# A change to a kernel

A Trainium2 kernel in Tile for eight cores. Each change is traced through the code before it is run; then its result is given, and at the end why.

## The inputs

From the reference program:

~~~python
kernel_name = 'mk_flamingo_gated_d1_seqx_r4_29505f'
~~~

The reference program's inputs, by name, type and shape, before any split over the cores:

~~~text
x: bfloat16 [8, 256, 512]
ctx_2048: bfloat16 [8, 256, 512]
g_xattn: bfloat16 [1]
g_ffn: bfloat16 [1]
L0_xattn_Wq: bfloat16 [256, 256]
L0_xattn_bq: bfloat16 [256]
L0_xattn_Wk: bfloat16 [256, 256]
L0_xattn_bk: bfloat16 [256]
L0_xattn_Wv: bfloat16 [256, 256]
L0_xattn_bv: bfloat16 [256]
L0_xattn_Wo: bfloat16 [256, 256]
L0_xattn_bo: bfloat16 [256]
L0_ffn_gate_w: bfloat16 [12, 512]
L0_ffn_w1: bfloat16 [12, 320, 512]
L0_ffn_w2: bfloat16 [12, 512, 320]
L0_ffn_w3: bfloat16 [12, 320, 512]
~~~

## The kernel

This version passes the check below. Lines that stand in the diff are not repeated here, as marked.

~~~python
# ... lines 1 to 5 stand in the diff
AF = mybir.ActivationFunctionType
ALU = mybir.AluOpType
PAIR = ("core_a", "core_b")
ALL = ("core_a", "core_b", "hbm")
CAP = 64
def input_shard_spec():
    return {
        "x": (ALL, None, None),
        "ctx_2048": (ALL, None, None),
        "L0_ffn_w1": (PAIR, None, "hbm"),
        "L0_ffn_w3": (PAIR, None, "hbm"),
        "L0_ffn_w2": (PAIR, "hbm", None),
    }
def kernel(tc, ins, outs):
    with tc.manual_schedule():
        body(tc, ins, outs)
def body(tc, ins, outs):
    nc = tc.nc
    pe, act, dve, pool, sp = nc.tensor, nc.scalar, nc.vector, nc.gpsimd, nc.sync
    from contextlib import ExitStack
    es = ExitStack()
    sb = es.enter_context(tc.sbuf_pool(name="sb", bufs=1))
    ps = es.enter_context(tc.psum_pool(name="ps", bufs=1))
    def T(shape, dt, name):
        return sb.tile(shape, dt, name=name)
    SA = ps.tile([128, 3, 512], f32, name="SA")
    SB = ps.tile([128, 3, 512], f32, name="SB")
    OB = ps.tile([128, 512], f32, name="OB")
    MB = ps.tile([128, 512], f32, name="MB")
    bank = [SA[:, 0, :], SA[:, 1, :], SA[:, 2, :], SB[:, 0, :], SB[:, 1, :], SB[:, 2, :], OB[:], MB[:]]
    hbank = [b.bitcast(bf16) for b in bank]
    ctx = T([128, 2, 512], bf16, "ctx")
    x = T([128, 2, 512], bf16, "x")
    Wk, Wq, Wv, Wo = [T([128, 2, 256], bf16, n) for n in ("Wk", "Wq", "Wv", "Wo")]
    rows = T([1, 3, 272], bf16, "rows")
    gts = T([128, 2], bf16, "gts")
    gate = T([12, 512], bf16, "gate")
    w1ab = T([128, 3, 2, 256], bf16, "w1ab")
    w3ab = T([128, 3, 2, 256], bf16, "w3ab")
    wc = T([128, 3, 256], bf16, "wc")
# ... lines 46 to 58 stand in the diff
        sp.dma_start(out=wc[0:64, j], in_=w1[j, 256:320, :])
# ... lines 60 to 93 stand in the diff
                pe.transpose(hbank[bk][:, cb * 256 + ob * 128:cb * 256 + ob * 128 + 128], src[:, ob, cb * 128:cb * 128 + 128], idn[:])
        return dst, hbank[bk][:, 0:512].rearrange("p (a b) -> p a b", a=2)
    Kt = [[T([128, 512], bf16, f"K{a}{p}") for p in range(2)] for a in range(2)]
    Qt = [[T([128, 512], bf16, f"Q{a}{p}") for p in range(2)] for a in range(2)]
    bqc = T([128, 4], f32, "bqc")
    xn1 = T([128, 2, 512], bf16, "xn1")
    def kproj(oc, p, bk, eng=None):
        o = 128 * oc + 16 * p
        for cb in range(2):
            pe.matmul(bank[bk], WkT[:, cb, o:o + 128], ctx[:, cb, :], start=(cb == 0), stop=(cb == 1))
        if eng is act:
            act.activation(Kt[oc][p][:], bank[bk], AF.Identity)
        else:
            dve.tensor_copy(Kt[oc][p][:], bank[bk])
    def qproj(oc, p, bk, eng=None):
        o = 128 * oc + 16 * p
        for cb in range(2):
            pe.matmul(bank[bk], WqT[:, cb, o:o + 128], xn1[:, cb, :], start=(cb == 0), stop=(cb == 1))
        c = oc * 2 + p
        if eng is act:
            act.activation(Qt[oc][p][:], bank[bk], AF.Identity, bias=bqc[:, c:c + 1])
        else:
# ... lines 116 to 139 stand in the diff
        for oc in range(2):
            for p in range(2):
                for sbp in range(2):
                    for i in range(4):
# ... lines 144 to 154 stand in the diff
                sblk = sbp * 2 + s
                pe.matmul(Sb[g % 2][:, u, s * 256:s * 256 + 256],
                          Kt[oc][p][32 * i:32 * i + 16, sblk * 128:sblk * 128 + 128],
# ... lines 158 to 193 stand in the diff
                    pe.matmul(bank[bk][:, s * 256:s * 256 + 256], ctx[:, cb, sblk * 128:sblk * 128 + 128], WvT[:, cb, :],
                              start=(cb == 0), stop=(cb == 1), skip_group_check=True)
            v = bank[bk].rearrange("p (s a q k) -> p s a q k", s=2, a=8, q=2)
            for q in range(2):
                dst = Vaug[:, hf * 2:hf * 2 + 2].rearrange("p s (a q) k -> p s a q k", q=2)[:, :, :, q, 16 * q:16 * q + 16]
                dve.tensor_copy(dst, v[:, :, :, q, :])
    mine = [T([128, 2048], bf16, f"mine{j}") for j in range(3)]
# ... lines 201 to 219 stand in the diff
    brow = T([1, 256], bf16, "brow")
# ... lines 221 to 232 stand in the diff
    def gate_prep():
# ... lines 234 to 373 stand in the diff
            for ob in range(2):
                pe.matmul(o, xn2[:, ob, hb * 128:hb * 128 + 128], P[j][:, ob].rearrange("p a b -> p (a b)"), start=(ob == 0), stop=(ob == 1), skip_group_check=True)
        for n, b in enumerate((b0, b1)):
            dst = XgT[j][:, 2 * n:2 * n + 2].rearrange("p a b c -> p (a b c)")
            if n == 0:
# ... lines 379 to 456 stand in the diff
~~~

## The check

Each version is built for the chip and then run in the instruction-level simulator with its race detector on. The run must end, and the outputs must be finite and agree with the reference within bounds. A version can fail by a data race, a semaphore race, a deadlock, NaN or inf, wrong values, a read of memory that it has not written, or a refusal by the build. The simulator fills memory that was never written with NaN and refuses most reads of bytes that still belong to an earlier tile. Tile gives a tile its slot at its first write; tiles of one tag take their slots in the order in which the code first writes them, while other ready work may be reordered; a deadlock over slots is found when the kernel is built. The race detector takes semaphore waits and drains, with what follows from them, as order. Queue order serves between TensorE's matmuls and transposes, except in the row-tile case below; on another engine it does not order a compute instruction's write after an earlier compute instruction's read, whatever the distance. It also counts as data races, when nothing orders them, two engines on one PSUM bank and 32-partition quadrant, reads included; two matmuls from different row tiles of one tiling mode into one bank and quadrant; and two Pool instructions in which different Q7 cores both read or both write the same 16 partitions, the cores being counted from each operand's start partition. A wait on an engine's compute instruction covers its earlier compute instructions. Most reads of SBUF or PSUM bytes last written under another tensor's name are refused, padding included.

## Change 1, to the kernel above

~~~diff
--- before.py
+++ after.py
@@ -1,5 +1,5 @@
 from concourse import mybir, bass
-from concourse.masks import make_identity
+from concourse.masks import make_identity, make_upper_triangular
 from concourse.libnrt import PhysicalAddress, logical_to_physical_core_id, get_dma_mask_from_physical
 bf16 = mybir.dt.bfloat16
 f32 = mybir.dt.float32
@@ -46,13 +46,13 @@
     w2r = T([128, 3, 2, 320], bf16, "w2r")
     def wsrc(n):
         return ins[n].rearrange("(a p) c -> p a c", p=128)
+    sp.dma_start(out=x[:], in_=ins["x"][0].rearrange("(a p) t -> p a t", p=128))
+    act.dma_start(out=Wk[:], in_=wsrc("L0_xattn_Wk"))
     sp.dma_start(out=ctx[:], in_=ins["ctx_2048"][0].rearrange("(a p) t -> p a t", p=128))
-    act.dma_start(out=x[:], in_=ins["x"][0].rearrange("(a p) t -> p a t", p=128))
-    sp.dma_start(out=Wk[:], in_=wsrc("L0_xattn_Wk"))
     act.dma_start(out=Wq[:], in_=wsrc("L0_xattn_Wq"))
+    sp.dma_start(out=rows[:, 0, 0:256], in_=ins["L0_xattn_bq"][:].unsqueeze(0))
     sp.dma_start(out=Wv[:], in_=wsrc("L0_xattn_Wv"))
     w1, w2, w3 = ins["L0_ffn_w1"], ins["L0_ffn_w2"], ins["L0_ffn_w3"]
-    sp.dma_start(out=rows[:, 0, 0:256], in_=ins["L0_xattn_bq"][:].unsqueeze(0))
     def wload(j):
         sp.dma_start(out=w1ab[:, j], in_=w1[j, 0:256, :].rearrange("(a p) h -> p a h", p=128))
         sp.dma_start(out=w3ab[:, j], in_=w3[j, 0:256, :].rearrange("(a p) h -> p a h", p=128))
@@ -60,34 +60,38 @@
         sp.dma_start(out=wc[64:128, j], in_=w3[j, 256:320, :])
         sp.dma_start(out=w2r[:, j], in_=w2[j].rearrange("(a p) f -> p a f", p=128))
     wload(0)
+    wload(1)
     sp.dma_start(out=gts[:, 0:1], in_=ins["g_xattn"][:].unsqueeze(0).broadcast_to([128, 1]))
     sp.dma_start(out=gts[:, 1:2], in_=ins["g_ffn"][:].unsqueeze(0).broadcast_to([128, 1]))
+    wload(2)
     sp.dma_start(out=rows[:, 1, 0:256], in_=ins["L0_xattn_bv"][:].unsqueeze(0))
     sp.dma_start(out=rows[:, 2, 0:256], in_=ins["L0_xattn_bo"][:].unsqueeze(0))
-    wload(1)
     sp.dma_start(out=Wo[:], in_=wsrc("L0_xattn_Wo"))
     for j in range(3):
         sp.dma_start(out=gate[4 * j:4 * j + 4, :], in_=ins["L0_ffn_gate_w"].rearrange("(k j) t -> j k t", j=3)[j])
-    wload(2)
+    ones = T([128, 512], bf16, "ones")
+    dve.memset(ones[:], 1.0)
     idn = T([128, 128], bf16, "idn")
     make_identity(nc, idn[:])
-    ones = T([128, 512], bf16, "ones")
-    dve.memset(ones[:], 1.0)
-    eps = T([128, 2], f32, "eps")
     mhalf = T([128, 2], f32, "mhalf")
-    dve.memset(mhalf[:], -0.5)
     WkT = T([128, 2, 272], bf16, "WkT")
     WqT = T([128, 2, 272], bf16, "WqT")
     WvT = T([128, 2, 256], bf16, "WvT")
-    dve.memset(rows[:, :, 256:272], 0.0)
+    oness = T([128, 2, 32], bf16, "oness")
+    Vaug = T([128, 4, 16, 32], bf16, "Vaug")
+    warm = T([128, 1], f32, "warm")
     dve.memset(WkT[:, :, 256:272], 0.0)
     dve.memset(WqT[:, :, 256:272], 0.0)
-    oness = T([128, 2, 32], bf16, "oness")
+    dve.memset(mhalf[:], -0.5)
+    dve.memset(rows[:, :, 256:272], 0.0)
     dve.memset(oness[:], 0.0)
     dve.memset(oness[:, 0, 0:16], 1.0)
     dve.memset(oness[:, 1, 16:32], 1.0)
-    Vaug = T([128, 4, 16, 32], bf16, "Vaug")
+    act.activation(warm[:], ones[:, 0:1], AF.Exp)
     pool.memset(Vaug[:], 0.0)
+    def spin(n, bk=6):
+        for _ in range(n):
+            pe.matmul(bank[bk], ones[:, 0:128], ones[:], start=True, stop=True, skip_group_check=True)
     def wtrans(src, bk, dst):
         for cb in range(2):
             for ob in range(2):
@@ -116,24 +120,30 @@
             dve.tensor_scalar(out=Qt[oc][p][:], in0=bank[bk], scalar1=bqc[:, c:c + 1], scalar2=None, op0=ALU.add)
     st1 = T([128, 2, 6], f32, "st1")
     mv1 = T([128, 2, 2], f32, "mv1")
+    eps = T([128, 2], f32, "eps")
     rs1 = T([128, 2], f32, "rs1")
-    d, s = wtrans(Wk, 0, WkT)
-    dve.tensor_copy(d[:, :, 0:256], s)
     for b in range(2):
         dve.bn_stats(st1[:, b, :], x[:, b, :])
+    for b in range(2):
         dve.bn_aggr(mv1[:, b, :], st1[:, b, :])
-    pool.tensor_scalar(out=eps[:], in0=mv1[:, :, 1], scalar1=1e-5, scalar2=None, op0=ALU.add)
+    dve.tensor_scalar(out=eps[:], in0=mv1[:, :, 1], scalar1=1e-5, scalar2=None, op0=ALU.add)
     pool.tensor_tensor(out=rs1[:], in0=eps[:], in1=mhalf[:], op=ALU.pow)
-    kproj(0, 0, 3, act)
-    d, s = wtrans(Wq, 1, WqT)
+    spin(9)
+    d, s = wtrans(Wk, 3, WkT)
     act.activation(d[:, :, 0:256], s, AF.Identity)
+    d, s = wtrans(Wq, 4, WqT)
+    act.activation(d[:, :, 0:256], s, AF.Identity)
+    kproj(0, 0, 5, act)
+    kproj(0, 1, 3, act)
+    wtrans(Wv, 7, WvT)
     for oc in range(2):
         for p in range(2):
             o = 128 * oc + 16 * p
-            pe.matmul(bank[7][:, oc * 2 + p:oc * 2 + p + 1], rows[0:1, 0, o:o + 128], ones[0:1, 0:1], start=True, stop=True, skip_group_check=True)
+            pe.matmul(bank[0][:, oc * 2 + p:oc * 2 + p + 1], rows[0:1, 0, o:o + 128], ones[0:1, 0:1], start=True, stop=True, skip_group_check=True)
+    dve.tensor_copy(bqc[:], bank[0][:, 0:4])
     for b in range(2):
         dve.tensor_scalar(out=xn1[:, b, :], in0=x[:, b, :], scalar1=mv1[:, b, 0:1], scalar2=rs1[:, b:b + 1], op0=ALU.subtract, op1=ALU.mult)
-    dve.tensor_copy(bqc[:], bank[7][:, 0:4])
+    spin(2)
     qproj(0, 0, 4, act)
     bus = []
     for th in range(2):
@@ -144,11 +154,12 @@
                         bus.append((th, oc, p, sbp, i))
     groups = [bus[a:a + 3] for a in range(0, len(bus), 3)]
     G = len(groups)
-    E = [T([128, 3, 512], bf16, f"E{i}") for i in range(3)]
+    NE = 4
+    E = [T([128, 3, 512], bf16, f"E{i}") for i in range(NE)]
     Sb = [SA, SB]
     attnT = T([128, 2, 512], bf16, "attnT")
-    osb = [T([128, 512], f32, f"osb{i}") for i in range(2)]
-    rec = [T([128, 256], f32, f"rec{i}") for i in range(2)]
+    osb = T([128, 512], f32, "osb")
+    rec = T([128, 256], f32, "rec")
     def scores(g):
         for s in range(2):
             for u, (th, oc, p, sbp, i) in enumerate(groups[g]):
@@ -158,36 +169,33 @@
                           Qt[oc][p][32 * i:32 * i + 16, th * 256:th * 256 + 256], start=True, stop=True, skip_group_check=True)
     def exps(g):
         n = len(groups[g])
-        act.activation(E[g % 3][:, 0:n, :], Sb[g % 2][:, 0:n, :], AF.Exp, scale=0.25)
-    def finish(th, oc, last):
-        k = oc
-        src = bank[6]
-        if not last:
-            dve.tensor_copy(osb[k][:], bank[6])
-            src = osb[k][:]
-        dve.reciprocal(rec[k][:], src[:, 256:512])
-        dve.tensor_tensor(out=attnT[:, oc, th * 256:th * 256 + 256], in0=src[:, 0:256], in1=rec[k][:], op=ALU.mult)
-    def pv(g):
-        segs = {}
-        for u, b in enumerate(groups[g]):
-            segs.setdefault((b[0], b[1]), []).append((u, b))
-        for (th, oc), lst in segs.items():
-            for s in range(2):
-                for kind in range(2):
-                    for u, (_, _, p, sbp, i) in lst:
-                        sblk = sbp * 2 + s
-                        first = p == 0 and sbp == 0 and s == 0 and kind == 0
-                        lhsT = Vaug[:, sblk, 8 * oc + 2 * i + p, :] if kind == 0 else oness[:, p, :]
-                        pe.matmul(bank[6][32 * i:32 * i + 32, kind * 256:kind * 256 + 256], lhsT,
-                                  E[g % 3][:, u, s * 256:s * 256 + 256], start=first, stop=True, skip_group_check=True)
-            last = lst[-1][1]
-            if last[2:] == (1, 1, 3):
-                finish(th, oc, th == 1 and oc == 1)
+        act.activation(E[g % NE][:, 0:n, :], Sb[g % 2][:, 0:n, :], AF.Exp, scale=0.25)
+    def finish(th, oc):
+        dve.tensor_copy(osb[:], bank[6])
+        dve.reciprocal(rec[:], osb[:, 256:512])
+        dve.tensor_tensor(out=attnT[:, oc, th * 256:th * 256 + 256], in0=osb[:, 0:256], in1=rec[:], op=ALU.mult)
+    def finish_piece(th, oc, q):
+        a = q * 128
+        dve.reciprocal(rec[:, a:a + 128], bank[6][:, 256 + a:384 + a])
+        dve.tensor_tensor(out=attnT[:, oc, th * 256 + a:th * 256 + a + 128], in0=bank[6][:, a:a + 128], in1=rec[:, a:a + 128], op=ALU.mult)
+    def pv(bt):
+        for s in range(2):
+            for kind in range(2):
+                for n in range(4 * bt, 4 * bt + 4):
+                    th, oc, p, sbp, i = bus[n]
+                    g, u = n // 3, n % 3
+                    sblk = sbp * 2 + s
+                    first = p == 0 and sbp == 0 and s == 0 and kind == 0
+                    lhsT = Vaug[:, sblk, 8 * oc + 2 * i + p, :] if kind == 0 else oness[:, p, :]
+                    pe.matmul(bank[6][32 * i:32 * i + 32, kind * 256:kind * 256 + 256], lhsT,
+                              E[g % NE][:, u, s * 256:s * 256 + 256], start=first, stop=True, skip_group_check=True)
+        if bt % 4 == 3 and bt < 15:
+            th, oc = bus[4 * bt][0:2]
+            finish(th, oc)
     def vproj():
-        d, s = wtrans(Wv, 7, WvT)
-        dve.tensor_copy(d[:], s)
+        dve.tensor_copy(WvT[:], hbank[7][:, 0:512].rearrange("p (a b) -> p a b", a=2))
         for hf in range(2):
-            bk = 2 if hf == 0 else 5
+            bk = 6 + hf
             for s in range(2):
                 for cb in range(2):
                     sblk = hf * 2 + s
@@ -201,19 +209,19 @@
     every = [T([128, 8, 2048], bf16, f"every{j}") for j in range(3)]
     for j in range(3):
         pool.memset(mine[j][64:128, 1792:2048], 0.0)
-    def wt13(j, hc):
+    def wt13(j, hc, bk):
         hs = slice(hc * 128, hc * 128 + 128)
         for n, src in enumerate((w1ab[:, j, 0, hs], w3ab[:, j, 0, hs], w1ab[:, j, 1, hs], w3ab[:, j, 1, hs], wc[:, j, hs])):
-            pe.transpose(hbank[7][:, n * 128:n * 128 + 128], src, idn[:])
-        dve.tensor_copy(mine[j][:, hc * 640:hc * 640 + 640], hbank[7][:, 0:640])
-    def wt2(j):
+            pe.transpose(hbank[bk][:, n * 128:n * 128 + 128], src, idn[:])
+        dve.tensor_copy(mine[j][:, hc * 640:hc * 640 + 640], hbank[bk][:, 0:640])
+    def wt2(j, bk):
         for c in range(2):
             for hb in range(2):
-                pe.transpose(hbank[7][:, c * 256 + hb * 128:c * 256 + hb * 128 + 128], w2r[:, j, hb, c * 128:c * 128 + 128], idn[:])
+                pe.transpose(hbank[bk][:, c * 256 + hb * 128:c * 256 + hb * 128 + 128], w2r[:, j, hb, c * 128:c * 128 + 128], idn[:])
         for hb in range(2):
-            pe.transpose(hbank[7][0:64, 512 + hb * 128:512 + hb * 128 + 128], w2r[:, j, hb, 256:320], idn[:])
-        dve.tensor_copy(mine[j][:, 1280:1792], hbank[7][:, 0:512])
-        dve.tensor_copy(mine[j][0:64, 1792:2048], hbank[7][0:64, 512:768])
+            pe.transpose(hbank[bk][0:64, 512 + hb * 128:512 + hb * 128 + 128], w2r[:, j, hb, 256:320], idn[:])
+        dve.tensor_copy(mine[j][:, 1280:1792], hbank[bk][:, 0:512])
+        dve.tensor_copy(mine[j][0:64, 1792:2048], hbank[bk][0:64, 512:768])
     tg = T([128, 2], f32, "tg")
     WoT = T([128, 2, 256], bf16, "WoT")
     bvc = T([128, 2], bf16, "bvc")
@@ -221,12 +229,14 @@
     gateT = T([128, 4, 12], bf16, "gateT")
     gsum = T([128, 12], f32, "gsum")
     def wo_prep():
+        act.activation(tg[:], gts[:], AF.Tanh)
         d, s = wtrans(Wo, 7, WoT)
         dve.tensor_scalar(out=d[:], in0=s, scalar1=tg[:, 0:1], scalar2=None, op0=ALU.mult)
     def bias_prep():
         for cb in range(2):
             pe.matmul(bank[7][:, 256 + cb:257 + cb], rows[0:1, 1, cb * 128:cb * 128 + 128], ones[0:1, 0:1], start=True, stop=True, skip_group_check=True)
         dve.tensor_copy(bvc[:], bank[7][:, 256:258])
+    def bias_prep2():
         for cb in range(2):
             pe.matmul(bank[7][0:1, 0:256], bvc[:, cb:cb + 1], WoT[:, cb, :], start=(cb == 0), stop=(cb == 1), skip_group_check=True)
         dve.scalar_tensor_tensor(out=brow[:], in0=rows[0:1, 2, 0:256], scalar=tg[0:1, 0:1], in1=bank[7][0:1, 0:256], op0=ALU.mult, op1=ALU.add)
@@ -234,140 +244,168 @@
         for tb in range(4):
             pe.transpose(hbank[7][:, tb * 12:tb * 12 + 12], gate[:, tb * 128:tb * 128 + 128], idn[0:12, 0:12])
         dve.tensor_copy(gateT[:].rearrange("p a b -> p (a b)"), hbank[7][:, 0:48])
+    def gate_prep2():
         for tb in range(4):
             pe.matmul(bank[7][:, 256:268], ones[:, 0:128], gateT[:, tb, :], start=(tb == 0), stop=(tb == 3), skip_group_check=True)
         dve.tensor_copy(gsum[:], bank[7][:, 256:268])
     x1 = T([128, 2, 512], f32, "x1")
     x1T = T([128, 4, 256], bf16, "x1T")
     st2 = T([128, 2, 2, 6], f32, "st2")
-    def x1_half(th, bk):
+    def x1_mm(th, bk, ob, cbs, rest):
         ts = slice(th * 256, th * 256 + 256)
+        o = bank[bk][:, ob * 256:ob * 256 + 256]
+        if rest:
+            pe.matmul(o, idn[:], x[:, ob, ts], start=(ob == 0), stop=False, skip_group_check=True)
+            pe.matmul(o, brow[0:1, ob * 128:ob * 128 + 128], ones[0:1, 0:256], start=False, stop=False, skip_group_check=True)
+        for cb in cbs:
+            pe.matmul(o, WoT[:, cb, ob * 128:ob * 128 + 128], attnT[:, cb, ts], start=False, stop=True, skip_group_check=True)
+    def x1_stats(th, bk, ob):
+        dve.bn_stats(st2[:, ob, th, :], bank[bk][:, ob * 256:ob * 256 + 256])
+    def x1t_mm(th, bk, tl, cbs, rest):
+        tb = th * 2 + tl
+        tsl = slice(tb * 128, tb * 128 + 128)
+        o = bank[bk][:, tl * 256:tl * 256 + 256]
+        if rest:
+            pe.matmul(o, ones[0:1, 0:128], brow[:], start=(tl == 0), stop=False, skip_group_check=True)
+            for ob in range(2):
+                pe.matmul(o[:, ob * 128:ob * 128 + 128], x[:, ob, tsl], idn[:], start=False, stop=False, skip_group_check=True)
+        for cb in cbs:
+            pe.matmul(o, attnT[:, cb, tsl], WoT[:, cb, :], start=False, stop=True, skip_group_check=True)
+    def x1a():
         for ob in range(2):
-            o = bank[bk][:, ob * 256:ob * 256 + 256]
-            for cb in range(2):
-                pe.matmul(o, WoT[:, cb, ob * 128:ob * 128 + 128], attnT[:, cb, ts], start=(cb == 0), stop=False, skip_group_check=True)
-            pe.matmul(o, idn[:], x[:, ob, ts], start=False, stop=False, skip_group_check=True)
-            pe.matmul(o, brow[0:1, ob * 128:ob * 128 + 128], ones[0:1, 0:256], start=False, stop=True, skip_group_check=True)
+            x1_mm(0, 7, ob, (), True)
+    def x1b():
         for ob in range(2):
-            dve.bn_stats(st2[:, ob, th, :], bank[bk][:, ob * 256:ob * 256 + 256])
-        dve.tensor_copy(x1[:, :, ts], bank[bk].rearrange("p (a b) -> p a b", a=2))
-    def x1t_half(th, bk, eng):
+            x1_mm(0, 7, ob, (0, 1), False)
+        for ob in range(2):
+            x1_stats(0, 7, ob)
+        dve.tensor_copy(x1[:, :, 0:256], bank[7].rearrange("p (a b) -> p a b", a=2))
+    def x1ta():
         for tl in range(2):
-            tb = th * 2 + tl
-            tsl = slice(tb * 128, tb * 128 + 128)
-            o = bank[bk][:, tl * 256:tl * 256 + 256]
-            for cb in range(2):
-                pe.matmul(o, attnT[:, cb, tsl], WoT[:, cb, :], start=(cb == 0), stop=False, skip_group_check=True)
-            pe.matmul(o, ones[0:1, 0:128], brow[:], start=False, stop=False, skip_group_check=True)
-            for ob in range(2):
-                pe.matmul(o[:, ob * 128:ob * 128 + 128], x[:, ob, tsl], idn[:], start=False, stop=True, skip_group_check=True)
-        dst = x1T[:, th * 2:th * 2 + 2, :].rearrange("p a b -> p (a b)")
-        if eng is act:
-            act.activation(dst, bank[bk], AF.Identity)
-        else:
-            dve.tensor_copy(dst, bank[bk])
+            x1t_mm(0, 7, tl, (), True)
+    def x1tb():
+        for tl in range(2):
+            x1t_mm(0, 7, tl, (0, 1), False)
+        dve.tensor_copy(x1T[:, 0:2, :].rearrange("p a b -> p (a b)"), bank[7])
     iota1 = T([128, 2, 4, CAP], bf16, "iota1")
     pool.iota(iota1[:], [[0, 2], [0, 4], [1, CAP]], base=1, channel_multiplier=0, allow_small_or_imprecise_dtypes=True)
     tri = T([128, 128], bf16, "tri")
-    from concourse.masks import make_upper_triangular
     make_upper_triangular(nc, tri[:], val=1.0, diag=True)
     gat = [T([128, 8, 512], bf16, f"gat{i}") for i in range(2)]
     H = [T([128, 2, 3, CAP], bf16, f"H{i}") for i in range(6)]
     for i in range(6):
         pool.memset(H[i][64:128, :, 2, :], 0.0)
-    act.activation(tg[:], gts[:], AF.Tanh)
     cc_cm = tc.collective(replica_groups=[list(range(8))], shared_outs=[e[:] for e in every], sems=3)
     cc = cc_cm.__enter__()
     incs = []
     def bcast(j):
         incs.append(cc.remote_dma_broadcast_einops(every[j][:], mine[j][:], remote_sem=cc.sems[j], repeat="R p f -> S p R f"))
-    def wunit(j, n):
+    def wu(j, n, bk=7):
         if n < 2:
-            wt13(j, n)
+            wt13(j, n, bk)
         else:
-            wt2(j)
+            wt2(j, bk)
             bcast(j)
-    bg = {}
-    seq = [lambda: kproj(1, 0, 7), lambda: qproj(1, 0, 7), lambda: wunit(0, 0), lambda: wunit(0, 1), lambda: wunit(0, 2),
-           lambda: kproj(1, 1, 7), lambda: qproj(1, 1, 7),
-           lambda: wunit(1, 0), lambda: wunit(1, 1), lambda: wunit(1, 2),
-           lambda: wunit(2, 0), lambda: wunit(2, 1), lambda: wunit(2, 2),
-           wo_prep, bias_prep, gate_prep, lambda: x1_half(0, 7), lambda: x1t_half(0, 7, dve)]
+    bg = {
+        0: [lambda: vproj(), lambda: qproj(0, 1, 5)],
+        1: [lambda: wu(0, 0), lambda: wu(0, 1, 6)],
+        2: [lambda: kproj(1, 0, 7)], 3: [lambda: qproj(1, 0, 7)], 4: [lambda: wu(0, 2)],
+        5: [lambda: kproj(1, 1, 7)], 6: [lambda: qproj(1, 1, 7)],
+        7: [lambda: wu(1, 0)], 8: [lambda: wu(1, 1)], 9: [lambda: wu(1, 2)],
+        10: [lambda: wu(2, 0)], 11: [lambda: wu(2, 1)], 12: [lambda: wu(2, 2)],
+        13: [wo_prep, bias_prep], 14: [gate_prep], 15: [bias_prep2, gate_prep2],
+        16: [x1a], 17: [x1b], 18: [x1ta], 19: [x1tb],
+    }
     scores(0)
-    vproj()
-    kproj(0, 1, 7)
-    qproj(0, 1, 7)
+    nb_done = 0
     for g in range(G):
         exps(g)
+        if g == 0:
+            for f in bg[0]:
+                f()
+            scores(1)
+            continue
         if g + 1 < G:
             scores(g + 1)
-        if g < len(seq):
-            seq[g]()
-        pv(g)
+        while nb_done < 16 and 4 * nb_done + 3 <= 3 * g - 1:
+            pv(nb_done)
+            nb_done += 1
+        for f in bg.get(g, []):
+            f()
+    scr = T([128, 1], f32, "scr")
+    act.activation(scr[:], tg[:, 0:1], AF.Silu)
+    for ob in range(2):
+        x1_mm(1, 4, ob, (0,), True)
+    for tl in range(2):
+        x1t_mm(1, 5, tl, (0,), True)
+    while nb_done < 16:
+        pv(nb_done)
+        nb_done += 1
     pool.memset(gat[0][:], 0.0)
     pool.memset(gat[1][:], 0.0)
-    scr = T([128, 1], f32, "scr")
-    act.activation(scr[:], tg[:, 0:1], AF.Silu)
-    x1_half(1, 0)
-    x1t_half(1, 1, act)
+    def logits(tb):
+        for ob in range(2):
+            pe.matmul(bank[2][:, ob * 16:ob * 16 + 12], x1T[:, tb, ob * 128:ob * 128 + 128], gateT[:, tb, :], start=(tb == 0 and ob == 0), stop=True, skip_group_check=True)
+    logits(0)
+    logits(1)
+    finish_piece(1, 1, 0)
+    finish_piece(1, 1, 1)
+    spin(3, 0)
+    x1t_mm(1, 5, 0, (1,), False)
+    act.activation(x1T[:, 2, :], bank[5][:, 0:256], AF.Identity)
+    spin(1, 0)
+    for ob in range(2):
+        x1_mm(1, 4, ob, (1,), False)
+    x1t_mm(1, 5, 1, (1,), False)
+    act.activation(x1T[:, 3, :], bank[5][:, 256:512], AF.Identity)
+    logits(2)
+    logits(3)
     mv2 = T([128, 2, 2], f32, "mv2")
     rs2 = T([128, 2], f32, "rs2")
     ve2 = T([128, 2], f32, "ve2")
     nm = T([128, 2], f32, "nm")
     nb = T([128, 2], f32, "nb")
-    for ob in range(2):
-        dve.bn_aggr(mv2[:, ob, :], st2[:, ob, :, :].rearrange("p a b -> p (a b)"))
-    pool.tensor_scalar(out=ve2[:], in0=mv2[:, :, 1], scalar1=1e-5, scalar2=None, op0=ALU.add)
-    pool.tensor_tensor(out=rs2[:], in0=ve2[:], in1=mhalf[:], op=ALU.pow)
-    dve.tensor_scalar(out=nm[:], in0=mv2[:, :, 0], scalar1=-1.0, scalar2=None, op0=ALU.mult)
-    for ob in range(2):
-        for tb in range(4):
-            pe.matmul(bank[2][:, ob * 16:ob * 16 + 12], x1T[:, tb, ob * 128:ob * 128 + 128], gateT[:, tb, :], start=(tb == 0), stop=(tb == 3), skip_group_check=True)
     lt = T([128, 2, 12], f32, "lt")
     top = T([128, 2, 8], f32, "top")
     M = T([128, 2, 12], bf16, "M")
     M1 = T([128, 2, 12], f32, "M1")
     for ob in range(2):
+        x1_stats(1, 4, ob)
+    for ob in range(2):
+        dve.bn_aggr(mv2[:, ob, :], st2[:, ob, :, :].rearrange("p a b -> p (a b)"))
+    dve.tensor_scalar(out=ve2[:], in0=mv2[:, :, 1], scalar1=1e-5, scalar2=None, op0=ALU.add)
+    pool.tensor_tensor(out=rs2[:], in0=ve2[:], in1=mhalf[:], op=ALU.pow)
+    dve.tensor_scalar(out=nm[:], in0=mv2[:, :, 0], scalar1=-1.0, scalar2=None, op0=ALU.mult)
+    for ob in range(2):
         dve.scalar_tensor_tensor(out=lt[:, ob, :], in0=gsum[:], scalar=nm[:, ob:ob + 1], in1=bank[2][:, ob * 16:ob * 16 + 12], op0=ALU.mult, op1=ALU.add)
+    for ob in range(2):
         dve.max(top[:, ob, :], lt[:, ob, :])
     dve.tensor_tensor(out=M[:], in0=lt[:], in1=top[:, :, 1:2].broadcast_to([128, 2, 12]), op=ALU.is_ge)
+    spin(4, 0)
     pe.matmul(bank[3][:, 0:12], tri[:], M[:, 0, :], start=True, stop=True, skip_group_check=True)
     pe.matmul(bank[3][:, 12:24], tri[:], M[:, 1, :], start=True, stop=False, skip_group_check=True)
     pe.matmul(bank[3][:, 12:24], ones[:, 0:128], M[:, 0, :], start=False, stop=True, skip_group_check=True)
+    spin(3, 0)
     PM = T([128, 2, 12], bf16, "PM")
     dve.tensor_tensor(out=PM[:], in0=bank[3][:, 0:24].rearrange("p (a b) -> p a b", a=2), in1=M[:], op=ALU.mult)
     dve.tensor_tensor(out=nb[:], in0=nm[:], in1=rs2[:], op=ALU.mult)
     xn2 = T([128, 2, 512], bf16, "xn2")
-    act.activation(xn2[:, 0, :], x1[:, 0, :], AF.Identity, bias=nb[:, 0:1], scale=rs2[:, 0:1])
-    act.activation(xn2[:, 1, :], x1[:, 1, :], AF.Identity, bias=nb[:, 1:2], scale=rs2[:, 1:2])
-    P = [T([128, 2, 4, CAP], bf16, f"P{j}") for j in range(3)]
+    x1p = bank[4].rearrange("p (a b) -> p a b", a=2)
+    pool.tensor_scalar(out=xn2[:, 1, 0:256], in0=x1[:, 1, 0:256], scalar1=mv2[:, 1, 0:1], scalar2=rs2[:, 1:2], op0=ALU.subtract, op1=ALU.mult)
+    act.activation(xn2[:, 0, 0:256], x1[:, 0, 0:256], AF.Identity, bias=nb[:, 0:1], scale=rs2[:, 0:1])
+    act.activation(xn2[:, 0, 256:512], x1p[:, 0, :], AF.Identity, bias=nb[:, 0:1], scale=rs2[:, 0:1])
+    act.activation(xn2[:, 1, 256:512], x1p[:, 1, :], AF.Identity, bias=nb[:, 1:2], scale=rs2[:, 1:2])
     def carve(t, n, shape_pat, **kw):
         flat = t[:] if len(t.shape) == 2 else t[:].rearrange({3: "p a b -> p (a b)", 4: "p a b c -> p (a b c)"}[len(t.shape)])
         return [flat[:, a * n:(a + 1) * n].rearrange(shape_pat, **kw) for a in range(flat.shape[1] // n)]
+    P = [t[:].rearrange("p (a b c) -> p a b c", a=2, b=4) for t in (Kt[0][0], Kt[0][1], Kt[1][0])]
     Pw = carve(w1ab, 512, "p (a b c) -> p a b c", a=2, b=4)
-    for j in range(3):
-        dve.tensor_tensor(out=P[j][:], in0=iota1[:], in1=PM[:, :, 4 * j:4 * j + 4].unsqueeze(3).broadcast_to([128, 2, 4, CAP]), op=ALU.is_equal)
-    dd = T([128, 2], f32, "dd")
-    tt = T([128, 2], f32, "tt")
-    lo = T([128, 2], f32, "lo")
-    hi = T([128, 2], f32, "hi")
-    cw = T([128, 2, 12], f32, "cw")
-    cwb = T([128, 2, 12], bf16, "cwb")
-    dve.tensor_tensor(out=dd[:], in0=top[:, :, 0], in1=top[:, :, 1], op=ALU.subtract)
-    dve.tensor_tensor(out=dd[:], in0=dd[:], in1=rs2[:], op=ALU.mult)
-    act.activation(tt[:], dd[:], AF.Tanh, scale=0.5)
-    dve.tensor_scalar(out=hi[:], in0=tt[:], scalar1=tg[:, 1:2], scalar2=None, op0=ALU.mult)
-    dve.tensor_scalar(out=lo[:], in0=tt[:], scalar1=-0.5, scalar2=0.5, op0=ALU.mult, op1=ALU.add)
-    dve.tensor_scalar(out=lo[:], in0=lo[:], scalar1=tg[:, 1:2], scalar2=None, op0=ALU.mult)
-    for ob in range(2):
-        dve.tensor_scalar(out=M1[:, ob, :], in0=lt[:, ob, :], scalar1=top[:, ob, 0:1], scalar2=hi[:, ob:ob + 1], op0=ALU.is_ge, op1=ALU.mult)
-        dve.scalar_tensor_tensor(out=cwb[:, ob, :], in0=M[:, ob, :], scalar=lo[:, ob:ob + 1], in1=M1[:, ob, :], op0=ALU.mult, op1=ALU.add)
     PwT = carve(w3ab, 256, "p (a b) -> p a b", a=2)
     XgT = (carve(Vaug, 1024, "p (a b c) -> p a b c", a=4, b=4) + carve(E[2], 1024, "p (a b c) -> p a b c", a=4, b=4))[:3]
     Yt = [E[i // 3][:, i % 3, :] for i in range(6)]
-    for j in range(3):
-        cc.wait_inc(cc.sems[j], incs[j], acquire=[every[j][:]])
-    cc_cm.__exit__(None, None, None)
+    fin = [t[:].rearrange("p (a b) -> p a b", a=2) for t in (Qt[0][0], Qt[0][1])]
+    def onehot(j):
+        dve.tensor_tensor(out=P[j], in0=iota1[:], in1=PM[:, :, 4 * j:4 * j + 4].unsqueeze(3).broadcast_to([128, 2, 4, CAP]), op=ALU.is_equal)
     def dispatch(j, b0, b1):
         for hb in range(4):
             o = bank[b0 if hb < 2 else b1][:, (hb % 2) * 256:(hb % 2) * 256 + 256]
@@ -379,78 +417,121 @@
                 dve.tensor_copy(dst, bank[b])
             else:
                 act.activation(dst, bank[b], AF.Identity)
+    dd = T([128, 2], f32, "dd")
+    tt = T([128, 2], f32, "tt")
+    lo = T([128, 2], f32, "lo")
+    hi = T([128, 2], f32, "hi")
+    cwb = T([128, 2, 12], bf16, "cwb")
+    def cweights():
+        dve.tensor_scalar(out=hi[:], in0=tt[:], scalar1=tg[:, 1:2], scalar2=None, op0=ALU.mult)
+        dve.tensor_scalar(out=lo[:], in0=tt[:], scalar1=-0.5, scalar2=0.5, op0=ALU.mult, op1=ALU.add)
+        dve.tensor_scalar(out=lo[:], in0=lo[:], scalar1=tg[:, 1:2], scalar2=None, op0=ALU.mult)
+        for ob in range(2):
+            dve.tensor_scalar(out=M1[:, ob, :], in0=lt[:, ob, :], scalar1=top[:, ob, 0:1], scalar2=hi[:, ob:ob + 1], op0=ALU.is_ge, op1=ALU.mult)
+            dve.scalar_tensor_tensor(out=cwb[:, ob, :], in0=M[:, ob, :], scalar=lo[:, ob:ob + 1], in1=M1[:, ob, :], op0=ALU.mult, op1=ALU.add)
     Sa = [T([128, 2, 3, CAP], bf16, f"Sa{i}") for i in range(2)]
     def stage1(pr, bx, by):
         j, q = pr // 2, pr % 2
         X = bank[bx][:, 0:384].rearrange("p (e c s) -> p e c s", e=2, c=3)
         Yb = bank[by][:, 0:256].rearrange("p (e c s) -> p e c s", e=2, c=2)
-        for e in range(2):
-            k = 2 * q + e
-            for n in range(5):
+        for n in (0, 2, 4, 1, 3):
+            for e in range(2):
+                k = 2 * q + e
                 o = (X[:, e, 0], Yb[:, e, 0], X[:, e, 1], Yb[:, e, 1], X[:, e, 2])[n]
                 for hb in range(4):
                     c0 = (hb % 2) * 640 + n * 128
                     pe.matmul(o, every[j][:, 2 * k + hb // 2, c0:c0 + 128], XgT[j][:, hb, k, :], start=(hb == 0), stop=(hb == 3), skip_group_check=True)
         S = Sa[pr % 2]
         act.activation(S[:], X, AF.Silu)
+        dve.tensor_tensor(out=H[pr][0:64, :, 2, :], in0=S[0:64, :, 2, :], in1=X[64:128, :, 2, :], op=ALU.mult)
         dve.tensor_tensor(out=H[pr][:, :, 0:2, :], in0=S[:, :, 0:2, :], in1=Yb, op=ALU.mult)
-        dve.tensor_tensor(out=H[pr][0:64, :, 2, :], in0=S[0:64, :, 2, :], in1=X[64:128, :, 2, :], op=ALU.mult)
-    def stage2(pr, bk):
-        j, q = pr // 2, pr % 2
-        for c in range(3):
-            for e in range(2):
-                k = 2 * q + e
-                pe.matmul(bank[bk][64 * e:64 * e + 64, :], H[pr][:, e, c, :], every[j][:, 2 * k:2 * k + 2, 1280 + c * 256:1536 + c * 256],
-                          start=(c == 0), stop=(c == 2), skip_group_check=True)
-        if pr % 2:
-            act.activation(Yt[pr], bank[bk], AF.Identity)
+    def stage2(j, hf, bk, eng):
+        for q in range(2):
+            pr = 2 * j + q
+            for c in range(3):
+                for e in range(2):
+                    k = 2 * q + e
+                    pe.matmul(bank[bk][64 * e:64 * e + 64, q * 256:q * 256 + 256], H[pr][:, e, c, :], every[j][:, 2 * k + hf, 1280 + c * 256:1536 + c * 256],
+                              start=(c == 0), stop=(c == 2), skip_group_check=True)
+        y = Yt[hf * 3 + j]
+        if eng is act:
+            act.activation(y, bank[bk], AF.Identity)
         else:
-            dve.tensor_copy(Yt[pr], bank[bk])
-    def pwt(j):
-        dve.tensor_tensor(out=Pw[j], in0=P[j][:], in1=cwb[:, :, 4 * j:4 * j + 4].unsqueeze(3).broadcast_to([128, 2, 4, CAP]), op=ALU.mult)
+            dve.tensor_copy(y, bank[bk])
+    def pw(j):
+        pool.tensor_tensor(out=Pw[j], in0=P[j], in1=cwb[:, :, 4 * j:4 * j + 4].unsqueeze(3).broadcast_to([128, 2, 4, CAP]), op=ALU.mult)
+    def pwt(j, bk):
         v = Pw[j].rearrange("p o (q e) s -> p o q (e s)", q=2)
         for q in range(2):
             for ob in range(2):
-                pe.transpose(hbank[2][:, (q * 2 + ob) * 128:(q * 2 + ob) * 128 + 128], v[:, ob, q, :], idn[:])
+                pe.transpose(hbank[bk][:, (q * 2 + ob) * 128:(q * 2 + ob) * 128 + 128], v[:, ob, q, :], idn[:])
         for q in range(2):
-            dve.tensor_copy(PwT[2 * j + q].rearrange("p a b -> p (a b)"), hbank[2][:, q * 256:q * 256 + 256])
-    def combine(pr):
-        for ob in range(2):
-            pe.matmul(bank[6 + ob], PwT[pr][:, ob, :], Yt[pr], start=(pr == 0), stop=(pr == 5), skip_group_check=True)
+            dve.tensor_copy(PwT[2 * j + q].rearrange("p a b -> p (a b)"), hbank[bk][:, q * 256:q * 256 + 256])
+    def combine(j, hf, bk):
+        for q in range(2):
+            pr = 2 * j + q
+            for ob in range(2):
+                pe.matmul(bank[bk][:, ob * 256:ob * 256 + 256], PwT[pr][:, ob, :], Yt[hf * 3 + j][:, q * 256:q * 256 + 256],
+                          start=(pr == 0 and ob == 0), stop=True, skip_group_check=True)
+    onehot(0)
+    dispatch(0, 0, 1)
+    onehot(1)
+    dve.tensor_tensor(out=dd[:], in0=top[:, :, 0], in1=top[:, :, 1], op=ALU.subtract)
+    dve.tensor_tensor(out=dd[:], in0=dd[:], in1=rs2[:], op=ALU.mult)
+    act.activation(tt[:], dd[:], AF.Tanh, scale=0.5)
+    onehot(2)
+    cweights()
     for j in range(3):
-        dispatch(j, 0, 1)
-    for pr in range(6):
-        if pr % 2 == 0:
-            pwt(pr // 2)
-        stage1(pr, 3 if pr % 2 == 0 else 0, 4 if pr % 2 == 0 else 1)
-        if pr >= 1:
-            stage2(pr - 1, 5)
-        if pr >= 2:
-            combine(pr - 2)
-    stage2(5, 5)
-    combine(4)
-    combine(5)
-    fin = [T([128, 512], bf16, f"fin{i}") for i in range(2)]
-    for ob in range(2):
-        dve.tensor_tensor(out=fin[ob][:], in0=bank[6 + ob], in1=x1[:, ob, :], op=ALU.add)
+        pw(j)
+    for j in range(3):
+        cc.wait_inc(cc.sems[j], incs[j], acquire=[every[j][:]])
+    cc_cm.__exit__(None, None, None)
+    dispatch(1, 2, 3)
+    dve.tensor_copy(x1[:, :, 256:512], x1p)
+    stage1(0, 5, 6)
+    dispatch(2, 0, 1)
+    stage1(1, 7, 4)
+    stage1(2, 5, 6)
+    pwt(0, 2)
+    stage1(3, 7, 4)
+    pwt(1, 3)
+    stage1(4, 5, 6)
+    pwt(2, 2)
+    stage1(5, 7, 4)
+    stage2(0, 0, 0, dve)
+    stage2(1, 0, 1, act)
+    stage2(2, 0, 2, dve)
+    combine(0, 0, 3)
+    combine(1, 0, 3)
+    stage2(0, 1, 0, act)
+    combine(2, 0, 3)
+    dve.tensor_tensor(out=fin[0], in0=bank[3].rearrange("p (a b) -> p a b", a=2), in1=x1[:, :, 0:256], op=ALU.add)
+    stage2(1, 1, 1, act)
+    stage2(2, 1, 2, dve)
+    combine(0, 1, 5)
+    combine(1, 1, 5)
+    combine(2, 1, 5)
+    dve.tensor_tensor(out=fin[1], in0=bank[5].rearrange("p (a b) -> p a b", a=2), in1=x1[:, :, 256:512], op=ALU.add)
     with tc.collective(replica_groups=[list(range(8))], shared_outs=[t[:] for t in gat], sems=2) as gc:
-        for arm in tc.SwitchCoreId([mybir.EngineType.Pool], n=256):
-            me = arm.logical % 8
-            p0 = logical_to_physical_core_id(arm.logical - me, arm.node_id_4, trn_type="TRN2")
-            pa = PhysicalAddress.from_phys(p0)
-            m = get_dma_mask_from_physical(int(arm) % 128, p0)
-            for i in range(2):
+        for i in range(2):
+            for arm in tc.SwitchCoreId([mybir.EngineType.Pool], n=256):
+                me = arm.logical % 8
+                p0 = logical_to_physical_core_id(arm.logical - me, arm.node_id_4, trn_type="TRN2")
+                pa = PhysicalAddress.from_phys(p0)
+                m = get_dma_mask_from_physical(int(arm) % 128, p0)
                 gc.remote_dma_fused([bass.RemoteDMATransfer(
-                    dma_engine_mask=m, srcs=[bass.Src(fin[i][:])],
+                    dma_engine_mask=m, srcs=[bass.Src(fin[i].rearrange("p a b -> p (a b)"))],
                     dsts=[bass.Dst(gat[i][:, me, :], rid=arm.pa.rid, pnc=pa.pnc, write_sem=gc.sems[i].sem)], alu_op=0)])
-        for arm in tc.SwitchCoreId([mybir.EngineType.Pool], n=256):
-            me = arm.logical % 8
-            base = arm.logical - me
-            p0 = logical_to_physical_core_id(base, arm.node_id_4, trn_type="TRN2")
-            tot = sum(bin(get_dma_mask_from_physical(logical_to_physical_core_id(base + r, arm.node_id_4, trn_type="TRN2"), p0)).count("1") for r in range(8))
-            if me == 0:
-                for i in range(2):
+        for i in range(2):
+            for arm in tc.SwitchCoreId([mybir.EngineType.Pool], n=256):
+                me = arm.logical % 8
+                base = arm.logical - me
+                p0 = logical_to_physical_core_id(base, arm.node_id_4, trn_type="TRN2")
+                tot = sum(bin(get_dma_mask_from_physical(logical_to_physical_core_id(base + r, arm.node_id_4, trn_type="TRN2"), p0)).count("1") for r in range(8))
+                if me == 0:
                     gc.wait_inc(gc.sems[i], tot, acquire=[gat[i][:]])
-    for i in range(2):
-        sp.dma_start(out=outs[0][:, 128 * i:128 * i + 128, :].rearrange("b p t -> p b t"), in_=gat[i][:])
+            for ob in range(2):
+                (sp if ob == 0 else act).dma_start(
+                    out=outs[0][:, 128 * ob:128 * ob + 128, 256 * i:256 * i + 256].rearrange("b p t -> p b t"),
+                    in_=gat[i][:].rearrange("p b (a t) -> p b a t", a=2)[:, :, ob, :])
     es.close()
~~~

### Trace

1. The hunks, in order:
   - The import of `make_upper_triangular` moves to the top.
   - Loads are reordered over `sp`/`act`.
   - Constants are reordered; `warm` and `spin` (bank 6 by default) are new.
   - Prologue: `eps` moves to DVE, Wk uses bank 3, Wq bank 4, Wv bank 7, `bqc` bank 0.
   - `E` has four buffers; `osb` and `rec` are single; `pv` works in batches of 4 units.
   - `vproj` uses banks 6 and 7; `wt13`/`wt2` take a bank.
   - x1 and x1T accumulate in split parts in banks 7, 4 and 5; logits go to bank 2.
   - `P` and `fin` become views of `Kt`/`Qt`; `xn2` is partly made on Pool; `pw` goes to Pool.
   - `stage2`/`combine` are split by feature half; sends, waits and output DMAs are regrouped.

2. Prologue. Does every matmul read written bytes? `ones` is memset before `spin(9)`. `kproj(0,1,3)` reads `WkT[:, cb, 16:144]`; with oc=1, p=1 the range is 144:272, and `dve.memset(WkT[:, :, 256:272], 0.0)` covers its tail. `rows[0:1, 0, o:o + 128]` reaches 272 and is memset there too. `bqc` is copied from bank 0 before `qproj(0, 0, 4, act)` uses it. The four K=1 column matmuls each clear bits, but none accumulates, so the data stays. `scores(0)` overwrites bank 0 after DVE's read, a dependency Tile tracks. `wtrans(Wv, 7, WvT)` leaves its transposes in bank 7, and `vproj` first copies them out. Closed.

3. Score and projection timing. `bus` has 2·2·2·2·4 = 64 units, so G = 22 and the last group has one unit. At g=0: `exps(0)`, `vproj`, `qproj(0,1,5)`, `scores(1)`. Bank 5 belongs to SB; DVE reads it before `scores(1)` writes it. p=1 begins at unit 8, in group 2, issued at g=1 after that qproj. oc=1 begins at unit 16, in group 5, issued at g=4; `kproj(1,0)`/`qproj(1,0)` ran at g=2 and 3. Unit 24 is in group 8, issued at g=7; its projections ran at g=5 and 6. All producers come first.

4. `pv` batches and the E ring. Batch bt runs when `4 * nb_done + 3 <= 3 * g - 1`. g=1: 3<=2 is false. g=2: 3<=5, pv(0). g=10: the limit is 29, so bt up to 6. g=21: 62, so bt up to 14; the tail runs 15. Every needed exp belongs to group g-1 or earlier. Could `exps(g)` destroy unread data in `E[g % 4]`? Group g-4 ends at unit 3g-10, whose batch ends no later than 3g-7, while iteration g-1 consumed batches ending up to 3g-4. The old data is consumed.

5. Bank 6 accumulation. `wu(0, 1, 6)` runs at g=1, after vproj's half and before pv(0). In `pv`, `first` is true for s=0, kind=0 of the first batch, once per i, each in its own 32-partition quadrant. The Trainium skill's PSUM page says this clears the whole 2 KiB bank on that quadrant, so kind=1 at columns 256.. overwrites first and accumulates afterwards. After bt 3, 7 and 11 `finish` copies bank 6 before the next start. bt 15 is read by two `finish_piece` calls covering 0:128 and 128:256. Each DVE multiply there has one PSUM input and `rec` in SBUF, which is legal.

6. Split x1 groups. Could a second start lose a partial sum? `x1_mm` starts only at ob==0, with the identity matmul; ob=1 finds cleared bits and overwrites. Bank 7 is untouched between `x1a` (g=16) and `x1b` (g=17), and between `x1ta` and `x1tb` (18, 19); pv uses bank 6. `brow` comes from `bias_prep2` at g=15, WoT from g=13. For th=1, bank 4 was last read by `exps(19)`; group 21 uses bank 3 only. `attnT[:, 0, 256:512]` is finished with bt 11, at g=16 (47<=47). The cb=1 parts come after the pieces. In bank 5, ACT reads columns 0:256 before PE adds to 256:512; same bank, two engines, same tensor, so Tile serializes them.

7. Logits. The only start is tb=0, ob=0; ob=1 overwrites cleared columns, later tb accumulate. `spin(3, 0)` and `spin(1, 0)` touch bank 0 alone. `gsum` exists from g=15, and `x1T[:, 0:2]` from g=19.

8. Row tiles. Scores with K=16 use row tile i, but distinct u lie in distinct banks, and both s of one u share the row tile. An ACT read separates reuse of the bank. K=1 matmuls start at partition 0. `x1t_mm(1, 5, ...)` follows scores of row tile 3 in bank 5, with `exps(19)` between. No pair of different row tiles of one mode is left adjacent in a bank.

9. Bank 4 reads by two engines: `x1_stats` on DVE, `xn2[:, :, 256:512]` on ACT, then `dve.tensor_copy(x1[:, :, 256:512], x1p)`. Is ACT against DVE ordered? ACT needs `nb`/`rs2`, which derive from the statistics. The late DVE copy follows DVE's copy in `dispatch(1, 2, 3)`, which waits for PE matmuls reading all of xn2. Then `stage1(1, 7, 4)` writes bank 4. Ordered both ways.

10. New Pool work. `xn2[:, 1, 0:256]` reads `x1[:, 1, 0:256]`, written in `x1b`, with pointers from SBUF. `pw` reads P, a Kt view, and `cwb`, writing w1ab. No PSUM operand appears and all start at partition 0, so cores match partitions. `pw` precedes `cc.wait_inc`, so no cycle arises there.

11. Reused tiles. `P` has 2·4·64 = 512 elements, exactly Kt; fin is 2·256 of Qt; scores have ended. Both keep the tensor's own name. XgT takes 2048 of Vaug and 1024 of E[2]'s 1536. Yt fills E[0] and E[1], last read by pv(15). Footprint: `E` grows by 3 KiB per partition; the second `osb`/`rec` (3 KiB), P (3 KiB) and fin (2 KiB) go, so it shrinks.

12. Experts. `stage2(j, hf, ...)` reads slot `2 * k + hf`, the output half formerly at position hf of `2k:2k+2`. Its q groups are complete before the next start, and the e groups lie in different quadrants. `combine` starts at pr==0, ob==0 only; bank 3 receives j=0,1,2 with no other writer, bank 5 likewise. Bank 3's `pwt(1, 3)` data was copied out earlier. `fin[0]` adds `x1[:, :, 0:256]` and `fin[1]` the other half, already copied in step 9. Columns agree.

13. Ending. Each `gat[i]` is memset before the collective. Pool sends i=0, i=1, then core 0 waits for each with its own semaphore and total. Output DMAs take `[:, :, ob, :]`, [128, 8, 256], to disjoint rows and columns, matching fin's (ob, t) layout. Other cores read memset zeros or finite data. The wait per semaphore is unchanged in value.

14. Nothing above leads to a failure. The riskiest new access is the second-half x1 kept in bank 4 and read by DVE, ACT, then DVE; it is closed by `dve.tensor_copy(x1[:, :, 256:512], x1p)` coming after dispatch and before `stage1(1, 7, 4)`. The remaining risk is a builder rule for the new Pool operands or the repeated core switches. The forecast is a pass.

Verdict before the run: it passes the check (chance of passing: 80 in 100).

### Result

The version passed the check.

## Why change 1 passed

A near version read memory that it had not written, or went out of bounds:

~~~text
concourse.bass_interp.WorkerFailure: Worker process crashed during simulation: 1 (exit code 1), 2 (exit code 1), 3 (exit code 1), 4 (exit code 1), 5 (exit code 1), 6 (exit code 1), 7 (exit code 1), 8 (exit code 1)
Worker 1 raised RuntimeError: Attempt to read data for sbuf tensor Q10_177 (id: 34) accessed memory that's uninitialized
(The other workers' errors are in this exception's `raised`, and on stderr.)
~~~

From that version to this one:

~~~diff
--- before.py
+++ after.py
@@ -310,6 +310,5 @@
         0: [lambda: vproj(), lambda: qproj(0, 1, 5)],
         1: [lambda: wu(0, 0), lambda: wu(0, 1, 6)],
-        2: [lambda: wu(0, 2)],
-        3: [lambda: kproj(1, 0, 7)], 4: [lambda: qproj(1, 0, 7)],
+        2: [lambda: kproj(1, 0, 7)], 3: [lambda: qproj(1, 0, 7)], 4: [lambda: wu(0, 2)],
         5: [lambda: kproj(1, 1, 7)], 6: [lambda: qproj(1, 1, 7)],
         7: [lambda: wu(1, 0)], 8: [lambda: wu(1, 1)], 9: [lambda: wu(1, 2)],
~~~

The easiest place to break was the order of the background table against the scores. In the loop, from g=1 on, `scores(g + 1)` is issued before `for f in bg.get(g, [])`, so a projection listed under g serves only the scores issued at g+1 or later; at g=0 alone the list runs before `scores(1)`.

Unit 16 is the first with oc=1. It lies in group 5 (units 15, 16, 17), and `scores(5)` is issued at g=4, reading `Qt[1][0]`, the tile named Q10.

Here `2: [lambda: kproj(1, 0, 7)], 3: [lambda: qproj(1, 0, 7)], 4: [lambda: wu(0, 2)],` writes K10 at g=2 and Q10 at g=3, one trip before the read.

The near version had `3: [lambda: kproj(1, 0, 7)], 4: [lambda: qproj(1, 0, 7)],`. K10 was still in time, but Q10 was written after `scores(5)` in the same trip. Its message names exactly `Q10_177` as uninitialized.

The deciding rule, that most reads need an earlier write (here, earlier in code order), comes from the check and the message. The other first reads hold: group 2 at g=1 follows `qproj(0, 1, 5)` at g=0, and group 8 at g=7 follows `qproj(1, 1, 7)` at g=6.

The trace in hindsight. The forecast was right. Step 3 decided it: "oc=1 begins at unit 16, in group 5, issued at g=4; `kproj(1,0)`/`qproj(1,0)` ran at g=2 and 3." The recount agrees, and this is the line on which the near version failed, though step 14 ranked the bank 4 reads as riskier.



The `pv` bounds, the E ring and the 3 KiB and 2 KiB footprint terms recount as written. In step 9 the DVE copy in `dispatch(1, 2, 3)` takes hb 0 and 1 only; it still covers `dispatch(0, 0, 1)` because earlier TensorE instructions are included.

As called here, `cc.wait_inc` only declares that a count will come and itself holds no engine. So step 10's reason, that `pw` precedes it, is not needed, and in step 13 the waits of core 0 execute nothing; the output DMAs are what they hold.

The pass settles step 14's doubts about Pool operands and repeated core switches, for build and simulator only; chip not run.

To carry over. When projections are rescheduled into a software-pipelined loop, compute for each the trip that issues its first reader, and check whether that reader stands before or after the background slot within the trip.
